# A change to a kernel

A Trainium2 kernel in raw Bass. Each change is traced through the code before it is run; then its result is given, and at the end why.

## The inputs

The reference program's inputs, by name, type and shape:

~~~text
x: float32 [50000, 256]
src: int32 [25000]
dst: int32 [25000]
edge_weight: float32 [25000]
L0_gnn_W: float32 [256, 256]
L1_gnn_W1: float32 [256, 1024]
L1_gnn_b1: float32 [1024]
L1_gnn_gamma: float32 [1024]
L1_gnn_beta: float32 [1024]
L1_gnn_W2: float32 [1024, 256]
L1_gnn_b2: float32 [256]
~~~

## The kernel

This version passes the check below. Parts that the changes do not touch are left out, as marked.

~~~python
def gnn_program(nc, x, src, dst, edge_weight, W, W1, b1, gamma, beta, W2, b2, out):
    from contextlib import ExitStack
    import concourse.bass as bass
    from concourse import mybir
    F32, F32R, I32 = mybir.dt.float32, mybir.dt.float32r, mybir.dt.int32
    ALU = mybir.AluOpType
    ACT = mybir.ActivationFunctionType
    P = 128
    N, D = x.shape
    E = src.shape[0]
    HID = W1.shape[1]
    KB = D // P
    MB = HID // P
# ... lines 14 to 16 left out
    GROUPS = COLS // QUAD
# ... lines 18 to 23 left out
    AHEAD = 4
    RING = (23, 8)
    LEAD = (25, 8)
    SPREAD = GROUPS - 4
    ROWS = 4
    CHUNK = P * ROWS
    FULL_CHUNKS = N // CHUNK
    TAIL_NODES = N - FULL_CHUNKS * CHUNK
    TAIL_ROWS = 3
    TAIL_P = TAIL_NODES // TAIL_ROWS
    assert TAIL_P * TAIL_ROWS == TAIL_NODES and TAIL_P <= P and TAIL_P % 16 == 0
    CHUNKS = FULL_CHUNKS + 1
# ... lines 36 to 39 left out
    COPY_PIECES = 10
    COPY_PARTS = 2500
# ... lines 42 to 47 stand in the diff
        return table[FULL_CHUNKS * CHUNK:N, :].rearrange("(p j) d -> p (j d)", j=TAIL_ROWS)
    with ExitStack() as ctx:
        def sb(name, shape, dt=F32):
            return ctx.enter_context(nc.sbuf_tensor(name, shape, dt))
        def sem(name):
            return ctx.enter_context(nc.semaphore(name))
# ... lines 54 to 58 left out
        before = sb("before", [P, P])
# ... lines 60 to 78 left out
        b2_bc = sb("b2_bc", [P, D])
# ... lines 80 to 82 left out
        bn_scale = sb("bn_scale", [P, MB])
        bn_std = sb("bn_std", [P, MB])
        bn_bias = sb("bn_bias", [P, MB])
        bn_mean = sb("bn_mean", [P, MB])
        def carve(arena, start, *shape):
            size = 1
            for n in shape:
                size *= n
            names = "abcd"[:len(shape)]
            flat = arena[:, start:start + size]
            tile = flat.rearrange(f"p ({' '.join(names)}) -> p {' '.join(names)}", **dict(zip(names, shape))) if len(shape) > 1 else flat
            return tile, start + size
        SLOT = QUAD * D
        LOADS = 4
# ... lines 97 to 103 left out
        BOTH_LAYERS = (RING[1] + 5) * SLOT + 2 * QUAD * QUAD * P + 2 * QUAD * P
# ... lines 105 to 112 left out
            "p (a x) -> p a x", a=QUAD)[:, :, 0:P] for s in range(2)]
        same_before = [carve(edge_same, 2 * QUAD * QUAD * P + s * QUAD * P, QUAD, P)[0] for s in range(2)]
# ... lines 115 to 154 stand in the diff
        counts = ps_a[:, 1, 0:QUAD * 2].rearrange("p (b t) -> p b t", t=2)[:, :, 0]
        ids_blank = sem("ids_blank")
# ... lines 157 to 205 left out
        gram_x_loaded = [sem(f"gram_x_loaded{s}") for s in range(LOADS)]
        gram_a_loaded = [sem(f"gram_a_loaded{s}") for s in range(LOADS)]
# ... lines 208 to 212 left out
        gram_used = sem("gram_used")
        bn_pe = sem("bn_pe")
# ... lines 215 to 227 stand in the diff
        hid_lo_ready = sem("hid_lo_ready")
        down_half = sem("down_half")
        down_done = sem("down_done")
        down_read = sem("down_read")
        out_ready = sem("out_ready")
        out_stored = [sem(f"out_stored{s}") for s in range(2)]
        out_retired = sem("out_retired")
# ... lines 235 to 252 left out
        def turns(eng, total, head, tail, step, loop=None, per=AHEAD):
# ... lines 254 to 268 left out
        def shape_of(n):
            return (TAIL_P, TAIL_ROWS) if isinstance(n, int) and n == CHUNKS - 1 else (P, ROWS)
        def has(n, ahead):
            return not isinstance(n, int) or n + ahead < CHUNKS
        def is_first(n):
            return isinstance(n, int) and n == 0
        def following(n, s, k):
            return n + 1, (s + 1) % LOADS, (k if s < LOADS - 1 else k + 1)
        def width(n):
# ... lines 278 to 283 stand in the diff
            step(0, 0, 0)
            def body(i):
                for u in range(1, LOADS + 1):
                    step(LOADS * i + u, u % LOADS, i + u // LOADS)
            if loop:
                loop(MAIN_PASSES, body)
            else:
                with eng.Fori(0, MAIN_PASSES) as i:
                    body(i)
            for n in range(MAIN_PASSES * LOADS + 1, CHUNKS):
                step(n, n % LOADS, n // LOADS)
        def chunk_schedule(eng, step, single=2):
# ... lines 296 to 300 left out
        def chunk_of(table, c):
            if isinstance(c, int) and c == CHUNKS - 1:
                return tail_chunk(table)
            return full_chunks(table)[bass.ds(c, 1), :, :].rearrange("c p e -> p (c e)")
        def tile_of(tile, c):
            p, j = shape_of(c)
            return tile[0:p, 0:j, :].rearrange("p j d -> p (j d)")
        @block.sync
        def _(sp):
            sp.sem_inc(out_retired, 2)
            def pieces(table):
# ... lines 312 to 351 left out
            def load_gram_agg(t):
                s = t.slot(LOADS)
                sp.dma_start(tile_of(agg_in[s], t.n), chunk_of(agg_table, t.n)).then_inc(gram_a_loaded[s], 16)
            def load_gram(t):
                if t.n_above(LOADS - 1):
                    sp.wait_ge(gram_h, t.n + 1)
# ... lines 358 to 360 left out
                load_gram_x(Turn(0, 0, c))
            sp.wait_ge(layers[1].retired, GROUPS + AHEAD)
# ... lines 363 to 404 stand in the diff
            pool.memset(gather_ids[1][:, :], 0).then_inc(ids_blank, 1)
            for t in (dump_ids, target_ids[0]):
# ... lines 407 to 443 left out
            for l in layers:
# ... lines 445 to 456 left out
                for t in range(GROUPS):
                    scatter(l, t)
                    if t < GROUPS - 1:
                        for op in range(gathers_before(l, t), gathers_before(l, t + 1)):
                            gather(l, op)
# ... lines 462 to 467 stand in the diff
                for p0, p1, cols in ((0, EVEN_ROWS, COLS), (EVEN_ROWS, FULL_EDGE_ROWS, COLS), (FULL_EDGE_ROWS, P, LAST_EDGES)):
                    act.dma_start(tile[p0:p1, 0:cols], ids[p0 * COLS:p0 * COLS + (p1 - p0) * cols].rearrange(
                        "(p c) -> p c", c=cols)).then_inc(loaded, 16)
# ... lines 471 to 544 left out
            def relu_norm(c, s, load):
                p, j = shape_of(c)
                for r in range(j):
                    ins = act.activation(relu_ln[s][0:p, r, :], x1_in[load][0:p, r, :], ACT.Relu,
                                         scale=norm_now[s][0:p, 0, r:r + 1], bias=norm_now[s][0:p, 1, r:r + 1])
# ... lines 550 to 556 left out
            def gram(t):
# ... lines 558 to 560 left out
                act.wait_ge(gram_h, t.n + LOADS + 1)
                act.wait_ge(gram_used, t.n + 1)
                p, j = shape_of(t.n)
                act.activation(gram_in[s][0:p, 0:j, 0, :], h[s][0:p, 0:j, :], ACT.Copy).then_inc(gram_hi, 1)
            gram_norm(Turn(0, 0, 0))
            turns(act, CHUNKS, 0, 4, gram)
            def prepare(n, s, k, half):
# ... lines 568 to 615 stand in the diff
                def __init__(self):
                    self.before, self.n = 0, 0
                def then(self, ins):
                    self.n += 1
                    ins.then_inc(dve_step, 1)
                    return self.n
                def wait(self, number=None):
                    dve.wait_ge(dve_step, self.before + (self.n if number is None else number))
# ... lines 624 to 684 left out
            def weigh_low(l, t):
                s, info = t.slot(2), info_now[t.slot(AHEAD)]
                for a in range(QUAD):
                    dve.wait_ge(l.rows_hi_ready, t.n * QUAD + a + 1)
                    ins = dve.scalar_tensor_tensor(rows_lo[s][:, a, :], normed[s][:, a, :], info[:, QUAD + a:QUAD + a + 1],
# ... lines 690 to 774 left out
            for l in layers:
# ... lines 776 to 782 left out
                SPLIT_AT = 8
                first = (1, SPLIT_AT)[l.n]
                for t in range(first):
# ... lines 786 to 797 stand in the diff
                        edge_step(l, Turn(i, l.ring, first + u))
# ... lines 799 to 804 left out
            chain.wait()
# ... lines 806 to 808 left out
            def pick_norm(c, s):
                dve.tensor_copy(norm_now[s][:, 0, :], node_rstd[:, bass.ds(c, 1), :].rearrange("p c j -> p (c j)"))
                dve.tensor_copy(norm_now[s][:, 1, :], node_shift[:, bass.ds(c, 1), :].rearrange("p c j -> p (c j)")).then_inc(norm_picked, 1)
# ... lines 812 to 822 left out
            def gram(t):
# ... lines 824 to 827 left out
                dve.tensor_tensor(gram_in[s][0:p, 0:j, 1, :], h[s][0:p, 0:j, :], gram_in[s][0:p, 0:j, 0, :].bitcast(F32),
                                  ALU.subtract).then_inc(gram_lo, 1)
            gram_add(Turn(0, 0, 0))
# ... lines 831 to 854 stand in the diff
            dve.scalar_tensor_tensor(mu_row[:, :], ps_a[:, 2, D:2 * D], 1.0 / N, gram_sum[:, :], ALU.mult,
                                     ALU.add).then_inc(bn_act, 1)
# ... lines 857 to 860 left out
            chain.wait()
# ... lines 862 to 864 left out
            chain.wait()
            chain.then(dve.scalar_tensor_tensor(cov[0][:, :], cov[0][:, :], 1.0 / N, ps_b[:, 1, 0:D], ALU.mult, ALU.subtract))
            dve.scalar_tensor_tensor(cov[1][:, P:D], cov[1][:, P:D], 1.0 / N, ps_b[:, 2, P:D], ALU.mult,
# ... lines 868 to 875 stand in the diff
                                  w1_f[:, i, :].rearrange("p (a n) -> p a n", a=2),
# ... lines 877 to 883 stand in the diff
            chain.then(dve.reciprocal(bn_scale[:, :], bn_std[:, :]))
            chain.wait()
            chain.then(dve.tensor_tensor(bn_scale[:, :], bn_scale[:, :], gamma_v, ALU.mult))
            chain.then(dve.tensor_tensor(bn_mean[:, :], b1_v, bn_mean[:, :], ALU.subtract))
            chain.wait()
# ... lines 889 to 939 stand in the diff
                pe.sem_inc(l.message_done, 2)
                pe.sem_inc(l.counted, 2)
            pe.sem_inc(gram_used, 2)
# ... lines 943 to 1013 left out
            def gram(t):
                s, p, j = t.slot(2), *shape_of(t.n)
                pe.wait_ge(gram_lo, t.n + 3)
                for r in range(j):
                    first = not t.per and t.n == 0 and r == 0
                    last = not t.per and t.n == CHUNKS - 1 and r == j - 1
# ... lines 1020 to 1035 left out
            pe.transpose(ps_b[:, 0, 0:P], cov[0][:, P:D], ident[:, :]).then_inc(bn_pe, 1)
# ... lines 1037 to 1042 left out
                ins.then_inc(bn_pe, 1)
            for m in range(MB):
# ... lines 1045 to 1075 stand in the diff
                    ins = pe.matmul(ps_b[:, 1, m:m + 1], w1_cov[:, 0, m * P:(m + 1) * P], ones[:, 0:1], start=True, stop=True)
# ... lines 1077 to 1097 stand in the diff
    from concourse import mybir
    from concourse.bass_utils import run_bass_kernel_spmd
# ... lines 1100 to 1110 left out
~~~

## The check

Each version is built for the chip and then run in the instruction-level simulator with its race detector on. The run must end, and the outputs must be finite and agree with the reference within bounds. A version can fail by a data race, a semaphore race, a deadlock, NaN or inf, wrong values, a read of memory that it has not written, or a refusal by the build. The simulator fills memory that was never written with NaN and refuses most reads of bytes that still belong to an earlier tile.

## Change 1, to the kernel above

~~~diff
--- before.py
+++ after.py
@@ -42,6 +42,7 @@
     assert N * D % (COPY_PIECES * COPY_PARTS) == 0
     x1_table = nc.dram_tensor("x1_table", (N + DUMP_ROWS, D), F32, kind="Internal").ap()
     agg_table = nc.dram_tensor("agg_table", (N + DUMP_ROWS, D), F32, kind="Internal").ap()
+    hT_table = nc.dram_tensor("hT_table", (D, CHUNK), F32, kind="Internal").ap()
     def full_chunks(table):
         return table[0:FULL_CHUNKS * CHUNK, :].rearrange("(c p j) d -> c p (j d)", p=P, j=ROWS)
     def tail_chunk(table):
@@ -115,40 +116,50 @@
         rows_hi = [carve(edge_rows, s * SLOT, QUAD, D)[0] for s in range(2)]
         rows_lo = [carve(edge_rows, (2 + s) * SLOT, QUAD, D)[0] for s in range(2)]
         summed_hi, summed_lo = (carve(edge_rows, 4 * SLOT + s * KB * QUAD * P, KB, QUAD * P)[0] for s in range(2))
-        HT_SIZE = KB * CHUNK
+        SQUARE = 32
+        BANDS = P // SQUARE
+        CB = D // SQUARE
+        HALF = CHUNK // 2
+        PAIRS = MB // 2
+        A11, A12, A22, S1, S2, S3, S4 = range(7)
+        B11, B22, B21, T1, T2, T3, T4 = range(7)
+        WEIGHT_PARTS, H_PARTS = 7, 7
+        HT_SIZE = H_PARTS * HALF
         late_r = sb("late_r", [P, 4 * HT_SIZE + 8 * CHUNK], F32R)
-        hT_hi = [carve(late_r, s * HT_SIZE, KB * CHUNK)[0] for s in range(2)]
-        hT_lo = [carve(late_r, (2 + s) * HT_SIZE, KB * CHUNK)[0] for s in range(2)]
+        hT_hi = [carve(late_r, s * HT_SIZE, HT_SIZE)[0] for s in range(2)]
+        hT_lo = [carve(late_r, (2 + s) * HT_SIZE, HT_SIZE)[0] for s in range(2)]
         hid_hi = [carve(late_r, 4 * HT_SIZE + m * CHUNK, CHUNK)[0] for m in range(4)]
         hid_lo = [carve(late_r, 4 * HT_SIZE + (4 + m) * CHUNK, CHUNK)[0] for m in range(4)]
         gram_in = [carve(late_r, s * ROWS * 2 * D, ROWS, 2, D)[0] for s in range(2)]
         late = sb("late", [P, BOTH_LAYERS - (4 * HT_SIZE + 8 * CHUNK)])
         agg_in = [carve(late, s * SLOT, ROWS, D)[0] for s in range(LOADS)]
+        t_f = carve(late, 2 * SLOT, 4 * HALF)[0]
+        hT_f = carve(late, 3 * SLOT, KB * CHUNK)[0]
         relu_ln = [carve(late, (4 + s) * SLOT, ROWS, D)[0] for s in range(2)]
-        h = [carve(late, (6 + s) * SLOT, ROWS, D)[0] for s in range(2)]
-        gram0, at = carve(late, 8 * SLOT, 2 * D)
+        p5_sb = carve(late, 5 * SLOT, HALF)[0]
+        gram0, at = carve(late, 6 * SLOT, 2 * D)
         gram1, at = carve(late, at, D + P)
-        gram_sum, at = carve(late, at, D)
-        mu_row, at = carve(late, at, D)
-        cov = [carve(late, at + k * D, D)[0] for k in range(KB)]
-        assert at + KB * D <= BOTH_LAYERS - (4 * HT_SIZE + 8 * CHUNK)
+        assert at <= BOTH_LAYERS - (4 * HT_SIZE + 8 * CHUNK)
         x1_rows = sb("x1_rows", [P, LOADS * SLOT])
         x1_in = [carve(x1_rows, s * SLOT, ROWS, D)[0] for s in range(LOADS)]
+        x1_out = x1_in[2:4]
         w1_f = sb("w1_f", [P, KB, HID])[:, :, :]
         w2_f = sb("w2_f", [P, MB, D])[:, :, :]
         w1_cov = w2_f.rearrange("p m d -> p (m d)").rearrange("p (k n) -> p k n", k=KB)
-        w1_hi = sb("w1_hi", [P, KB, HID], F32R)[:, :, :]
-        w1_lo = sb("w1_lo", [P, KB, HID], F32R)[:, :, :]
+        w1_mixed = w2_f.rearrange("p m d -> p (m d)").rearrange("p (f g n) -> p f g n", f=4, g=PAIRS)
+        w1_hi = sb("w1_hi", [P, WEIGHT_PARTS, PAIRS, P], F32R)[:, :, :, :]
+        w1_lo = sb("w1_lo", [P, WEIGHT_PARTS, PAIRS, P], F32R)[:, :, :, :]
         w2_hl = sb("w2_hl", [P, MB, 2, D], F32R)[:, :, :, :]
         node_std = sb("node_std", [P, CHUNKS, ROWS])
         node_rstd = sb("node_rstd", [P, CHUNKS, ROWS])
         node_shift = sb("node_shift", [P, CHUNKS, ROWS])
-        hid = [sb(f"hid{s}", [P, CHUNK])[:, :] for s in range(2)]
-        h_turned = [sb(f"h_turned{s}", [P, SLOT]) for s in range(2)]
-        hT_f = [sb(f"hT_f{s}", [P, KB * CHUNK]) for s in range(2)]
-        SQUARE = 32
-        BANDS = P // SQUARE
-        CB = D // SQUARE
+        hid_rows = sb("hid_rows", [P, 2 * CHUNK])
+        hid = [carve(hid_rows, s * CHUNK, CHUNK)[0] for s in range(2)]
+        gram_sum, mu_row, cov0, cov1 = (carve(hid_rows, s * D, D)[0] for s in range(4))
+        cov = [cov0, cov1]
+        h_rows = sb("h_rows", [P, 2 * SLOT])
+        h = [carve(h_rows, s * SLOT, ROWS, D)[0] for s in range(2)]
+        h_turned = carve(h_rows, SLOT, SLOT)[0]
         out_sb = [zeros[:, s * ROWS * D:(s + 1) * ROWS * D].rearrange("p (j d) -> p j d", j=ROWS) for s in range(2)]
         ps_a = ctx.enter_context(nc.psum_tensor("ps_a", [P, 4, 512], F32))
         ps_b = ctx.enter_context(nc.psum_tensor("ps_b", [P, 4, 512], F32))
@@ -215,13 +226,27 @@
         bn_act = sem("bn_act")
         bn_ready = sem("bn_ready")
         w12_split = sem("w12_split")
-        main_loaded = [sem(f"main_loaded{s}") for s in range(LOADS)]
+        main_loaded = [sem(f"main_loaded{s}") for s in range(2)]
+        x1_out_loaded = [sem(f"x1_out_loaded{s}") for s in range(2)]
         ln_ready = sem("ln_ready")
         h_ready = sem("h_ready")
         turned_ready = sem("turned_ready")
-        hT_loaded = [sem(f"hT_loaded{s}") for s in range(2)]
+        hT_stored = sem("hT_stored")
+        hT_loaded = sem("hT_loaded")
+        t1_ready = sem("t1_ready")
+        t2_ready = sem("t2_ready")
+        t_ready = sem("t_ready")
         hT_hi_ready = sem("hT_hi_ready")
         hT_lo_ready = sem("hT_lo_ready")
+        p5_done = sem("p5_done")
+        p5_taken = sem("p5_taken")
+        p1_done = sem("p1_done")
+        u2_seeded = sem("u2_seeded")
+        p6_done = sem("p6_done")
+        u2_read = sem("u2_read")
+        p7_done = sem("p7_done")
+        u3_read = sem("u3_read")
+        up_ready = sem("up_ready")
         up_done = sem("up_done")
         hid_ready = sem("hid_ready")
         hid_hi_ready = sem("hid_hi_ready")
@@ -278,6 +303,26 @@
             return shape_of(n)[1] * P
         def turn_of(s, k):
             return 2 * k + s // 2
+        def after_next(n, s, k):
+            return following(*following(n, s, k))
+        def quarters(i):
+            pair = ps_a[:, 2 * (i % 2):2 * (i % 2) + 2, :].rearrange("p t (v x) -> p (t v) x", v=2)
+            return pair
+        def band_rows(table, n):
+            if isinstance(n, int) and n == CHUNKS - 1:
+                start, whole = FULL_CHUNKS * CHUNK, TAIL_P // SQUARE
+                full = table[start:start + whole * SQUARE * TAIL_ROWS, :].rearrange("(a b q) d -> q b a d", a=whole, q=TAIL_ROWS)
+                rest = table[start + whole * SQUARE * TAIL_ROWS:N, :].rearrange("(a b q) d -> q b a d", a=1, q=TAIL_ROWS)
+                for q in range(TAIL_ROWS):
+                    yield full[q, :, :, :], slice(q * SQUARE, (q + 1) * SQUARE), slice(0, whole)
+                    yield rest[q, :, :, :], slice(q * SQUARE, q * SQUARE + TAIL_P % SQUARE), slice(whole, whole + 1)
+            else:
+                chunks = table[0:FULL_CHUNKS * CHUNK, :].rearrange("(c a b q) d -> c q b a d", a=BANDS, b=SQUARE, q=ROWS)
+                for q in range(ROWS):
+                    yield (chunks[bass.ds(n, 1), q, :, :, :].rearrange("c b a d -> b (c a) d"),
+                           slice(q * SQUARE, (q + 1) * SQUARE), slice(0, BANDS))
+        def moved_rows(n):
+            return 16 * (2 * TAIL_ROWS if isinstance(n, int) and n == CHUNKS - 1 else ROWS)
         def halves(j):
             return range(0, 2), range(2, j)
         def main_schedule(eng, step, loop=None):
@@ -363,42 +408,53 @@
             turns(sp, CHUNKS, LOADS, 4, load_gram)
             sp.wait_ge(gram_h, CHUNKS + LOADS)
             def load_main(n, s):
-                sp.dma_start(tile_of(x1_in[s], n), chunk_of(x1_table, n)).then_inc(main_loaded[s], 16)
-                sp.dma_start(tile_of(agg_in[s], n), chunk_of(agg_table, n)).then_inc(main_loaded[s], 16)
-            def turn_h(n, s, k):
-                s2 = s % 2
+                sp.dma_start(tile_of(x1_in[s % 2], n), chunk_of(x1_table, n)).then_inc(main_loaded[s % 2], 16)
+                sp.dma_start(tile_of(agg_in[s % 2], n), chunk_of(agg_table, n)).then_inc(main_loaded[s % 2], 16)
+            def load_x1_out(n, s):
+                for rows, parts, bands in band_rows(x1_table, n):
+                    sp.dma_start(x1_out[s % 2][parts, bands, :], rows).then_inc(x1_out_loaded[s % 2], 16)
+            def turn_h(n):
                 columns = width(n) // BANDS
                 sp.wait_ge(turned_ready, n + 1)
-                turned_in = h_turned[s2].rearrange("p (k c t) -> p k c t", k=KB, c=BANDS)
-                turned_out = hT_f[s2][:, 0:KB * width(n)].rearrange("p (k t) -> p k t", k=KB)
+                by_band = hT_table.rearrange("(c e) t -> e c t", e=SQUARE)
                 for a in range(BANDS):
-                    for c in range(BANDS):
-                        sp.dma_start(turned_out[c * SQUARE:(c + 1) * SQUARE, :, a * columns:(a + 1) * columns],
-                                     turned_in[a * SQUARE:(a + 1) * SQUARE, :, c, 0:columns]).then_inc(hT_loaded[s2], 16)
-            def load_and_store(n, s, k, load=True):
+                    rows = h_turned[a * SQUARE:(a + 1) * SQUARE, :].rearrange("e (c t) -> e c t", c=CB)
+                    sp.dma_start(by_band[:, :, a * columns:(a + 1) * columns], rows[:, :, 0:columns]).then_inc(hT_stored, 16)
+                sp.wait_ge(hT_stored, 16 * BANDS * n + 16 * BANDS)
+                sp.dma_start(hT_f[:, 0:KB * width(n)].rearrange("p (k t) -> p k t", k=KB),
+                             hT_table[:, 0:width(n)].rearrange("(k p) t -> p k t", p=P)).then_inc(hT_loaded, 16)
+            def store(n, s, k):
                 sp.wait_ge(out_ready, n + 1)
-                if load:
-                    load_main(n + LOADS, s)
-                sp.dma_start(chunk_of(out, n), tile_of(out_sb[s % 2], n)).then_inc(out_stored[s % 2], 16)
-                sp.wait_ge(out_stored[s % 2], 16 * turn_of(s, k) + 16)
+                for rows, parts, bands in band_rows(out, n):
+                    sp.dma_start(rows, out_sb[s % 2][parts, bands, :]).then_inc(out_stored[s % 2], 16)
+                if has(n, 2):
+                    load_x1_out(n + 2, s)
+                if has(n, 5):
+                    sp.wait_ge(h_ready, n + 4)
+                    load_main(n + 5, s + 5)
+                if has(n, 3):
+                    turn_h(n + 3)
+                sp.wait_ge(out_stored[s % 2], 16 * ROWS * turn_of(s, k) + moved_rows(n))
                 sp.sem_inc(out_retired, 1)
-            for n in range(LOADS):
+            load_main(0, 0)
+            load_main(1, 1)
+            turn_h(0)
+            load_x1_out(0, 0)
+            load_x1_out(1, 1)
+            for n in (2, 3):
+                sp.wait_ge(h_ready, n - 1)
                 load_main(n, n)
-            turn_h(0, 0, 0)
-            turn_h(1, 1, 0)
-            turn_h(2, 2, 0)
-            load_and_store(0, 0, 0)
-            STORE_PASSES = (CHUNKS - LOADS - 2) // LOADS
+            turn_h(1)
+            sp.wait_ge(h_ready, 3)
+            load_main(4, 4)
+            turn_h(2)
+            store(0, 0, 0)
+            STORE_PASSES = (CHUNKS - 1 - 5 - 1) // LOADS
             with sp.Fori(0, STORE_PASSES) as i:
                 for u in range(1, LOADS + 1):
-                    here = LOADS * i + u, u % LOADS, i + u // LOADS
-                    turn_h(*following(*following(*here)))
-                    load_and_store(*here)
+                    store(LOADS * i + u, u % LOADS, i + u // LOADS)
             for n in range(STORE_PASSES * LOADS + 1, CHUNKS):
-                here = n, n % LOADS, n // LOADS
-                if n + 2 < CHUNKS:
-                    turn_h(*following(*following(*here)))
-                load_and_store(*here, load=n + LOADS < CHUNKS)
+                store(n, n % LOADS, n // LOADS)
         @block.gpsimd
         def _(pool):
             dump_pattern = [[0, GROUPS], [1, QUAD]]
@@ -462,6 +518,39 @@
                         wait_message(l, t + 1)
                     pool.wait_ge(l.scattered[t % 2], (t // 2 + 1) * (16 * QUAD))
                     pool.sem_inc(l.retired, 1)
+            def add_agg(n, s, k):
+                p, j = shape_of(n)
+                pool.wait_ge(ln_ready, n + 1)
+                pool.wait_ge(main_loaded[s % 2], 32 * turn_of(s, k) + 32)
+                if not is_first(n):
+                    pool.wait_ge(turned_ready, n)
+                by_square = h[0].rearrange("p j d -> p (j d)").rearrange("p (c j e) -> p j c e", c=CB, e=SQUARE)
+                pool.tensor_tensor(by_square[0:p, 0:j, :, :],
+                                   relu_ln[0][0:p, 0:j, :].rearrange("p j (c e) -> p j c e", e=SQUARE),
+                                   agg_in[s % 2][0:p, 0:j, :].rearrange("p j (c e) -> p j c e", e=SQUARE), ALU.add).then_inc(h_ready, 1)
+            def mix_h(n):
+                half = width(n) // 2
+                b12, b11, b22, b21 = (hT_f[:, q * half:(q + 1) * half] for q in range(4))
+                t1, t2, t3, t4 = (t_f[:, q * half:(q + 1) * half] for q in range(4))
+                pool.wait_ge(hT_loaded, 16 * n + 16)
+                if not is_first(n):
+                    pool.wait_ge(hT_lo_ready, 2 * n)
+                pool.tensor_tensor(t1, b12, b11, ALU.subtract).then_inc(t1_ready, 1)
+                pool.tensor_tensor(t3, b22, b12, ALU.subtract)
+                pool.wait_ge(t1_ready, n + 1)
+                pool.tensor_tensor(t2, b22, t1, ALU.subtract).then_inc(t2_ready, 1)
+                pool.wait_ge(t2_ready, n + 1)
+                pool.tensor_tensor(t4, b21, t2, ALU.subtract).then_inc(t_ready, 1)
+            def main(n, s, k):
+                if has(n, 2):
+                    add_agg(*after_next(n, s, k))
+                if has(n, 1):
+                    mix_h(n + 1)
+            pool.wait_ge(gram_used, CHUNKS + 2)
+            add_agg(0, 0, 0)
+            add_agg(1, 1, 0)
+            mix_h(0)
+            main_schedule(pool, main)
         @block.scalar
         def _(act):
             def load_edges(tile, ids, loaded):
@@ -568,48 +657,70 @@
                 p, j = shape_of(n)
                 if half == 0:
                     act.wait_ge(norm_picked, CHUNKS + n + 1)
-                    act.wait_ge(main_loaded[s], 32 * k + 32)
+                    act.wait_ge(main_loaded[s % 2], 32 * turn_of(s, k) + 32)
+                    if not is_first(n):
+                        act.wait_ge(h_ready, n)
                 for r in halves(j)[half]:
-                    ins = act.activation(relu_ln[s % 2][0:p, r, :], x1_in[s][0:p, r, :], ACT.Relu,
+                    ins = act.activation(relu_ln[0][0:p, r, :], x1_in[s % 2][0:p, r, :], ACT.Relu,
                                          scale=norm_now[s % 2][0:p, 0, r:r + 1], bias=norm_now[s % 2][0:p, 1, r:r + 1])
                 if half == 1:
                     ins.then_inc(ln_ready, 1)
             act.wait_ge(gram_used, CHUNKS + 2)
             act.activation(gram0[:, :], ps_a[:, 0, :], ACT.Copy)
             act.activation(gram1[:, :], ps_a[:, 1, 0:D + P], ACT.Copy).then_inc(bn_act, 1)
-            def take_hT(n, s, k):
-                columns = KB * width(n)
-                act.wait_ge(hT_loaded[s % 2], 16 * BANDS * BANDS * (turn_of(s, k) + 1))
-                act.activation(hT_hi[s % 2][:, 0:columns], hT_f[s % 2][:, 0:columns], ACT.Copy).then_inc(hT_hi_ready, 1)
+            def take_hT(n, s):
+                half = width(n) // 2
+                act.wait_ge(hT_loaded, 16 * n + 16)
+                act.activation(hT_hi[s % 2][:, 0:T1 * half], hT_f[:, half:4 * half], ACT.Copy).then_inc(hT_hi_ready, 1)
+            def take_mixed(n, s):
+                half = width(n) // 2
+                act.wait_ge(t_ready, n + 1)
+                act.activation(hT_hi[s % 2][:, T1 * half:H_PARTS * half], t_f[:, 0:4 * half], ACT.Copy).then_inc(hT_hi_ready, 1)
             prepare(0, 0, 0, 0)
             prepare(0, 0, 0, 1)
             prepare(1, 1, 0, 0)
             prepare(1, 1, 0, 1)
-            take_hT(0, 0, 0)
+            take_hT(0, 0)
+            take_mixed(0, 0)
             act.wait_ge(bn_pe, 3 + KB)
             act.activation(bn_std[:, :], ps_b[:, 1, 0:MB], ACT.Sqrt, bias=eps_col[:, :]).then_inc(bn_act, 1)
+            def seed(n, i):
+                half = width(n) // 2
+                act.wait_ge(p1_done, PAIRS * n + i + 1)
+                act.activation(quarters(i)[:, 2, 0:half], quarters(i)[:, 0, 0:half], ACT.Copy).then_inc(u2_seeded, 1)
+            def relu_hidden(n, m):
+                w = width(n)
+                i, lower = m // 2, m % 2
+                act.wait_ge(up_done, MB * n + m + 1)
+                if m >= 2 or not is_first(n):
+                    act.wait_ge(hid_lo_ready, MB * n + m - 1)
+                from_ps = quarters(i)[:, 1:3, 0:w // 2] if lower else quarters(i)[:, 0:4:3, 0:w // 2]
+                act.activation(hid[m % 2][:, 0:w].rearrange("p (v x) -> p v x", v=2), from_ps, ACT.Relu,
+                               scale=bn_scale[:, m:m + 1], bias=bn_bias[:, m:m + 1]).then_inc(hid_ready, 1)
+                if m >= 4 or not is_first(n):
+                    act.wait_ge(down_done, MB * n + m - 3)
+                act.wait_ge(hid_ready, MB * n + m + 1)
+                act.activation(hid_hi[m % 4][:, 0:w], hid[m % 2][:, 0:w], ACT.Copy).then_inc(hid_hi_ready, 1)
             def main(n, s, k):
-                w = width(n)
-                if is_first(n):
-                    act.wait_ge(bn_ready, 1)
-                for m in range(MB):
-                    act.wait_ge(up_done, MB * n + m + 1)
-                    if m >= 2:
-                        act.wait_ge(hid_lo_ready, MB * n + m - 1)
-                    elif not (isinstance(n, int) and n == 0):
-                        act.wait_ge(hid_lo_ready, MB * n + m - 1)
-                    by_row = ps_a[:, 2 + m % 2, 0:w].rearrange("p (a r b) -> p r a b", a=BANDS, b=SQUARE)
-                    act.activation(hid[m % 2][:, 0:w].rearrange("p (r a b) -> p r a b", a=BANDS, b=SQUARE), by_row, ACT.Relu,
-                                   scale=bn_scale[:, m:m + 1], bias=bn_bias[:, m:m + 1]).then_inc(hid_ready, 1)
-                    if m >= 4 or not (isinstance(n, int) and n == 0):
-                        act.wait_ge(down_done, MB * n + m - 3)
-                    act.wait_ge(hid_ready, MB * n + m + 1)
-                    act.activation(hid_hi[m % 4][:, 0:w], hid[m % 2][:, 0:w], ACT.Copy).then_inc(hid_hi_ready, 1)
-                    if m in (3, 4) and has(n, 2):
-                        prepare(*following(*following(n, s, k)), m - 3)
-                    if m == 6 and has(n, 1):
-                        take_hT(*following(n, s, k))
+                for i in range(PAIRS):
+                    seed(n, i)
+                    if i == 2 and has(n, 1):
+                        take_hT(n + 1, s + 1)
+                    if i > 0:
+                        relu_hidden(n, 2 * i - 1)
+                    elif not is_first(n):
+                        relu_hidden(n - 1, MB - 1)
+                    if i == 0 and has(n, 2):
+                        prepare(*after_next(n, s, k), 1)
+                    if i == 2 and has(n, 1):
+                        take_mixed(n + 1, s + 1)
+                    if i == 3 and has(n, 3):
+                        prepare(*following(*after_next(n, s, k)), 0)
+                    relu_hidden(n, 2 * i)
+            prepare(2, 2, 0, 0)
+            act.wait_ge(bn_ready, 1)
             main_schedule(act, main)
+            relu_hidden(CHUNKS - 1, MB - 1)
         @block.vector
         def _(dve):
             class Chain:
@@ -786,12 +897,27 @@
                     edge_step(l, Turn(0, 0, t))
                 if l.n == 1:
                     dve.wait_ge(w12_loaded, 16 * 6)
-                    chain.then(dve.tensor_copy(w1_hi, w1_f))
                     chain.then(dve.tensor_copy(w2_hl[:, :, 0, :], w2_f))
                     chain.wait()
-                    dve.tensor_tensor(w1_lo, w1_f, w1_hi.bitcast(F32), ALU.subtract)
-                    dve.tensor_tensor(w2_hl[:, :, 1, :], w2_f, w2_hl[:, :, 0, :].bitcast(F32),
-                                      ALU.subtract).then_inc(w12_split, 1)
+                    chain.then(dve.tensor_tensor(w2_hl[:, :, 1, :], w2_f, w2_hl[:, :, 0, :].bitcast(F32), ALU.subtract))
+                    chain.wait()
+                    w1_block = w1_f.rearrange("p k (g h n) -> p k h g n", g=PAIRS, h=2)
+                    a11, a21, a12, a22 = (w1_block[:, kb, half, :, :] for kb in range(KB) for half in range(2))
+                    s1, s2, s3, s4 = (w1_mixed[:, f, :, :] for f in range(4))
+                    chain.then(dve.tensor_tensor(s1, a21, a22, ALU.add))
+                    chain.then(dve.tensor_tensor(s3, a11, a21, ALU.subtract))
+                    chain.wait()
+                    chain.then(dve.tensor_tensor(s2, s1, a11, ALU.subtract))
+                    chain.wait()
+                    chain.then(dve.tensor_tensor(s4, a12, s2, ALU.subtract))
+                    chain.wait()
+                    parts = ((A11, a11), (A12, a12), (A22, a22), (S1, s1), (S2, s2), (S3, s3), (S4, s4))
+                    for at, part in parts:
+                        chain.then(dve.tensor_copy(w1_hi[:, at, :, :], part))
+                    chain.wait()
+                    for at, part in parts:
+                        ins = dve.tensor_tensor(w1_lo[:, at, :, :], part, w1_hi[:, at, :, :].bitcast(F32), ALU.subtract)
+                    ins.then_inc(w12_split, 1)
                 passes = (0, (GROUPS - first - (AHEAD + 2)) // l.ring)[l.n]
                 def edge_pass(i):
                     for u in range(l.ring):
@@ -831,24 +957,18 @@
             turns(dve, CHUNKS, 0, 4, gram)
             pick_norm(0, 0)
             pick_norm(1, 1)
-            def hT_low(n, s):
-                columns = KB * width(n)
-                dve.wait_ge(hT_hi_ready, n + 1)
-                dve.tensor_tensor(hT_lo[s % 2][:, 0:columns], hT_f[s % 2][:, 0:columns], hT_hi[s % 2][:, 0:columns].bitcast(F32),
+            def hT_low(n, s, mixed):
+                half = width(n) // 2
+                blocks = slice(T1 * half, H_PARTS * half) if mixed else slice(0, T1 * half)
+                whole = t_f[:, 0:4 * half] if mixed else hT_f[:, half:4 * half]
+                dve.wait_ge(hT_hi_ready, 2 * n + (2 if mixed else 1))
+                dve.tensor_tensor(hT_lo[s % 2][:, blocks], whole, hT_hi[s % 2][:, blocks].bitcast(F32),
                                   ALU.subtract).then_inc(hT_lo_ready, 1)
-            def add_agg(n, s, k):
-                p, j = shape_of(n)
-                dve.wait_ge(ln_ready, n + 1)
-                dve.wait_ge(main_loaded[s], 32 * k + 32)
-                by_square = h[s % 2].rearrange("p j d -> p (j d)").rearrange("p (c j e) -> p j c e", c=CB, e=SQUARE)
-                dve.tensor_tensor(by_square[0:p, 0:j, :, :],
-                                  relu_ln[s % 2][0:p, 0:j, :].rearrange("p j (c e) -> p j c e", e=SQUARE),
-                                  agg_in[s][0:p, 0:j, :].rearrange("p j (c e) -> p j c e", e=SQUARE), ALU.add).then_inc(h_ready, 1)
-            def turn_squares(n, s, k):
+            def turn_squares(n):
                 dve.wait_ge(h_ready, n + 1)
-                if not (isinstance(n, int) and n < 2):
-                    dve.wait_ge(hT_loaded[s % 2], 16 * BANDS * BANDS * turn_of(s, k))
-                dve.transpose(h_turned[s % 2][:, :], h[s % 2].rearrange("p j d -> p (j d)")).then_inc(turned_ready, 1)
+                if not is_first(n):
+                    dve.wait_ge(hT_stored, 16 * BANDS * n)
+                dve.transpose(h_turned, h[0].rearrange("p j d -> p (j d)")).then_inc(turned_ready, 1)
             dve.wait_ge(gram_used, CHUNKS + 2)
             chain.then(dve.tensor_scalar(gram_sum[:, :], ps_a[:, 2, 0:D], 1.0 / N, None, ALU.mult))
             chain.wait()
@@ -868,8 +988,8 @@
                                      ALU.subtract).then_inc(bn_act, 1)
             dve.wait_ge(bn_pe, 2)
             dve.tensor_copy(cov[1][:, 0:P], ps_b[:, 0, 0:P]).then_inc(bn_act, 1)
-            add_agg(0, 0, 0)
-            turn_squares(0, 0, 0)
+            turn_squares(0)
+            pick_norm(2, 0)
             for i in range(KB):
                 dve.wait_ge(bn_pe, 3 + i)
                 dve.tensor_tensor(w1_cov[:, i, :].rearrange("p (a n) -> p a n", a=2),
@@ -877,7 +997,8 @@
                                   ps_a[:, 2 * i:2 * i + 2, :], ALU.mult).then_inc(bn_act, 1)
             dve.wait_ge(bn_act, 4 + KB)
             dve.tensor_tensor(w1_cov[:, 0, :], w1_cov[:, 0, :], w1_cov[:, 1, :], ALU.add).then_inc(bn_act, 1)
-            hT_low(0, 0)
+            hT_low(0, 0, False)
+            hT_low(0, 0, True)
             dve.wait_ge(bn_pe, 3 + KB)
             chain.then(dve.tensor_tensor(bn_mean[:, :], ps_b[:, 2, 0:MB], b1_v, ALU.add))
             dve.wait_ge(bn_act, 6 + KB)
@@ -889,51 +1010,79 @@
             chain.then(dve.tensor_tensor(bn_bias[:, :], bn_scale[:, :], bn_mean[:, :], ALU.mult))
             chain.wait()
             dve.tensor_tensor(bn_bias[:, :], bn_bias[:, :], beta_v, ALU.add).then_inc(bn_ready, 1)
-            def read_down(n, s):
-                p, j = shape_of(n)
-                dve.wait_ge(out_retired, n + 1)
-                for half, rows in enumerate(halves(j)):
-                    if half == 0:
-                        dve.wait_ge(down_half, n + 1)
-                    else:
-                        dve.wait_ge(down_done, MB * n + MB)
-                    r0, r1 = rows[0], rows[-1] + 1
-                    chain.then(dve.tensor_tensor(out_sb[s][0:p, r0:r1, :], ps_b[0:p, r0:r1, 0:D],
-                                                 b2_bc[0:p, :].rearrange("p (a d) -> p a d", a=1).to_broadcast([p, r1 - r0, D]), ALU.add))
-                    chain.wait()
-                    dve.tensor_tensor(out_sb[s][0:p, r0:r1, :], out_sb[s][0:p, r0:r1, :], ps_b[0:p, r0:r1, D:2 * D],
-                                      ALU.add).then_inc(down_read, 1)
-            def finish(n, s):
-                p, j = shape_of(n)
+            def take_p5(n, i):
+                half = width(n) // 2
+                dve.wait_ge(p5_done, PAIRS * n + i + 1)
+                dve.tensor_copy(p5_sb[:, 0:half], quarters(i)[:, 1, 0:half]).then_inc(p5_taken, 1)
+            def add_p5_to_u2(n, i):
+                half = width(n) // 2
+                dve.wait_ge(p5_taken, PAIRS * n + i + 1)
+                dve.wait_ge(p6_done, PAIRS * n + i + 1)
+                dve.tensor_tensor(quarters(i)[:, 3, 0:half], quarters(i)[:, 2, 0:half], p5_sb[:, 0:half], ALU.add).then_inc(u2_read, 1)
+            def add_p5_to_u3(n, i):
+                half = width(n) // 2
+                dve.wait_ge(p7_done, PAIRS * n + i + 1)
+                dve.tensor_tensor(quarters(i)[:, 1, 0:half], quarters(i)[:, 2, 0:half], p5_sb[:, 0:half], ALU.add).then_inc(u3_read, 1)
+            def hidden_low(n, m):
+                w = width(n)
+                dve.wait_ge(hid_hi_ready, MB * n + m + 1)
+                if m >= 4 or not is_first(n):
+                    dve.wait_ge(down_done, MB * n + m - 3)
+                dve.tensor_tensor(hid_lo[m % 4][:, 0:w], hid[m % 2][:, 0:w], hid_hi[m % 4][:, 0:w].bitcast(F32),
+                                  ALU.subtract).then_inc(hid_lo_ready, 1)
+            def read_down(n, s, half):
+                p = width(n) // BANDS
+                bands = slice(2 * half, 2 * half + 2)
+                if half == 0:
+                    dve.wait_ge(out_retired, n + 1)
+                    dve.wait_ge(down_half, n + 1)
+                else:
+                    dve.wait_ge(down_done, MB * n + MB)
+                chain.then(dve.tensor_tensor(out_sb[s % 2][0:p, bands, :], ps_b[0:p, bands, 0:D],
+                                             b2_bc[0:p, :].rearrange("p (a d) -> p a d", a=1).to_broadcast([p, 2, D]), ALU.add))
+                chain.wait()
+                dve.tensor_tensor(out_sb[s % 2][0:p, bands, :], out_sb[s % 2][0:p, bands, :], ps_b[0:p, bands, D:2 * D],
+                                  ALU.add).then_inc(down_read, 1)
+            def finish(n, s, k):
+                p = width(n) // BANDS
                 dve.wait_ge(down_read, 2 * n + 2)
-                dve.scalar_tensor_tensor(out_sb[s % 2][0:p, 0:j, :], out_sb[s % 2][0:p, 0:j, :], 0.0, x1_in[s][0:p, 0:j, :],
+                dve.wait_ge(x1_out_loaded[s % 2], 16 * ROWS * turn_of(s, k) + moved_rows(n))
+                dve.scalar_tensor_tensor(out_sb[s % 2][0:p, :, :], out_sb[s % 2][0:p, :, :], 0.0, x1_out[s % 2][0:p, :, :],
                                          ALU.max, ALU.add).then_inc(out_ready, 1)
+            def preceding(n, s, k):
+                return n - 1, (s - 1) % LOADS, (k if s > 0 else k - 1)
             def main(n, s, k):
-                w = width(n)
-                first = is_first(n)
-                if not first:
-                    read_down(n - 1, 1 - s % 2)
-                for m in range(MB):
-                    dve.wait_ge(hid_hi_ready, MB * n + m + 1)
-                    if m >= 4 or not first:
-                        dve.wait_ge(down_done, MB * n + m - 3)
-                    dve.tensor_tensor(hid_lo[m % 4][:, 0:w], hid[m % 2][:, 0:w], hid_hi[m % 4][:, 0:w].bitcast(F32),
-                                      ALU.subtract).then_inc(hid_lo_ready, 1)
-                    if m == 0 and has(n, 1):
-                        turn_squares(*following(n, s, k))
-                    if m == 2 and not first:
-                        finish(n - 1, (s - 1) % LOADS)
-                    if m == 4 and has(n, 3):
+                for i in range(PAIRS):
+                    before = not (is_first(n) and i == 0)
+                    last = (n, 2 * i) if i else (n - 1, MB)
+                    take_p5(n, i)
+                    if before:
+                        hidden_low(last[0], last[1] - 2)
+                    if i == 0 and has(n, 1):
+                        turn_squares(n + 1)
+                    if i == 1 and not is_first(n):
+                        read_down(n - 1, s - 1, 0)
+                    if i == 2 and has(n, 1):
+                        hT_low(n + 1, s + 1, False)
+                    if i == 3 and not is_first(n):
+                        finish(*preceding(n, s, k))
+                    add_p5_to_u2(n, i)
+                    if i == 1 and not is_first(n):
+                        read_down(n - 1, s - 1, 1)
+                    if before:
+                        hidden_low(last[0], last[1] - 1)
+                    add_p5_to_u3(n, i)
+                    if i == 0 and has(n, 3):
                         pick_norm(n + 3, (s + 1) % 2)
-                    if m == 6 and has(n, 1):
-                        hT_low(n + 1, s + 1)
-                    if m == 7 and has(n, 2):
-                        add_agg(*following(*following(n, s, k)))
-            add_agg(1, 1, 0)
-            pick_norm(2, 0)
+                    if i == 2 and has(n, 1):
+                        hT_low(n + 1, s + 1, True)
             main_schedule(dve, main, loop=lambda passes, body: looped(passes, 2 * LOADS, body))
-            read_down(CHUNKS - 1, (CHUNKS - 1) % 2)
-            finish(CHUNKS - 1, (CHUNKS - 1) % LOADS)
+            end = CHUNKS - 1, (CHUNKS - 1) % LOADS, (CHUNKS - 1) // LOADS
+            hidden_low(CHUNKS - 1, MB - 2)
+            hidden_low(CHUNKS - 1, MB - 1)
+            read_down(*end[0:2], 0)
+            read_down(*end[0:2], 1)
+            finish(*end)
         @block.tensor
         def _(pe):
             for l in layers:
@@ -1045,31 +1194,61 @@
                 for k in range(KB):
                     ins = pe.matmul(ps_b[:, 2, m:m + 1], w1_f[:, k, m * P:(m + 1) * P], mu_col[:, k:k + 1],
                                     start=(k == 0), stop=(k == KB - 1))
-            def up(n, s, m):
-                w = width(n)
-                if m == 0:
-                    pe.wait_ge(hT_lo_ready, n + 1)
-                if m >= 2 or not is_first(n):
-                    pe.wait_ge(hid_ready, MB * n + m - 1)
-                cols = slice(m * P, (m + 1) * P)
-                terms = [(w_part, h_part[s % 2], kb) for kb in range(KB)
-                         for w_part, h_part in ((w1_hi, hT_hi), (w1_hi, hT_lo), (w1_lo, hT_hi))]
-                for t, (w_part, h_part, kb) in enumerate(terms):
-                    ins = pe.matmul(ps_a[:, 2 + m % 2, 0:w], w_part[:, kb, cols], h_part[:, kb * w:(kb + 1) * w],
-                                    start=(t == 0), stop=(t == len(terms) - 1))
-                ins.then_inc(up_done, 1)
-            def down(n, m, half=None):
-                p, j = shape_of(n)
-                pe.wait_ge(hid_hi_ready, MB * n + m + 1)
-                pe.wait_ge(hid_lo_ready, MB * n + m + 1)
-                if m == 0 and not (isinstance(n, int) and n == 0):
-                    pe.wait_ge(down_read, 2 * n)
+            def product(n, s, i, number):
+                weight, part, to, first = {1: (A11, B11, 0, True), 2: (A12, B21, 0, False), 3: (S4, B22, 3, False),
+                                           4: (A22, T4, 2, False), 5: (S1, T1, 1, True), 6: (S2, T2, 2, False),
+                                           7: (S3, T3, 2, False)}[number]
+                half = width(n) // 2
+                cols = slice(part * half, (part + 1) * half)
+                terms = ((w1_hi, hT_hi), (w1_hi, hT_lo), (w1_lo, hT_hi))
+                for t, (w_part, h_part) in enumerate(terms):
+                    ins = pe.matmul(quarters(i)[:, to, 0:half], w_part[:, weight, i, :], h_part[s % 2][:, cols],
+                                    start=(first and t == 0), stop=(t == len(terms) - 1), skip_group_check=True)
+                return ins
+            def p5(n, s, i):
+                if i == 0:
+                    pe.wait_ge(hT_lo_ready, 2 * n + 2)
+                if i >= 2 or not is_first(n):
+                    pe.wait_ge(hid_ready, MB * n + 2 * i - 2)
+                product(n, s, i, 5).then_inc(p5_done, 1)
+            def p1(n, s, i):
+                product(n, s, i, 1).then_inc(p1_done, 1)
+            def p6_p2(n, s, i):
+                pe.wait_ge(u2_seeded, PAIRS * n + i + 1)
+                product(n, s, i, 6).then_inc(p6_done, 1)
+                product(n, s, i, 2)
+            def p7_p3(n, s, i):
+                pe.wait_ge(u2_read, PAIRS * n + i + 1)
+                product(n, s, i, 7).then_inc(p7_done, 1)
+                product(n, s, i, 3).then_inc(up_done, 1)
+            def p4(n, s, i):
+                pe.wait_ge(u3_read, PAIRS * n + i + 1)
+                product(n, s, i, 4).then_inc(up_done, 1)
+            def down(n, m, a):
+                p = width(n) // BANDS
+                if a == 0:
+                    pe.wait_ge(hid_hi_ready, MB * n + m + 1)
+                    pe.wait_ge(hid_lo_ready, MB * n + m + 1)
+                if m == 0 and a % 2 == 0 and not is_first(n):
+                    pe.wait_ge(down_read, 2 * n - 1 + a // 2)
                 w2 = w2_hl[:, m, :, :].rearrange("p t d -> p (t d)")
-                for r in (range(j) if half is None else halves(j)[half]):
-                    cols = slice(r * P, (r + 1) * P)
-                    pe.matmul(ps_b[:, r, :], hid_hi[m % 4][:, cols], w2, start=(m == 0), stop=(m == MB - 1), skip_group_check=True)
-                    ins = pe.matmul(ps_b[:, r, 0:D], hid_lo[m % 4][:, cols], w2[:, 0:D], start=False, stop=(m == MB - 1), skip_group_check=True)
-                ins.then_inc(down_half if half == 0 else down_done, 1)
+                at = (a if m % 2 else (a + 2) % BANDS) * p
+                pe.matmul(ps_b[0:p, a, :], hid_hi[m % 4][:, at:at + p], w2, start=(m == 0), stop=(m == MB - 1), skip_group_check=True)
+                ins = pe.matmul(ps_b[0:p, a, 0:D], hid_lo[m % 4][:, at:at + p], w2[:, 0:D], start=False, stop=(m == MB - 1),
+                                skip_group_check=True)
+                if a == BANDS - 1:
+                    ins.then_inc(down_done, 1)
+                elif m == MB - 1 and a == 1:
+                    ins.then_inc(down_half, 1)
+            def downs(n, i):
+                groups = {0: [(n - 1, 5), (n - 1, 6)], 1: [(n - 1, 7), (n, 0)], 2: [(n, 0), (n, 1), (n, 2)], 3: [(n, 3), (n, 4)]}[i]
+                for n_of, m in groups:
+                    if is_first(n) and m >= 5:
+                        continue
+                    for a in range(BANDS):
+                        if m == 0 and (a < 2) != (i == 1):
+                            continue
+                        yield n_of, m, a
             def column_sums():
                 pe.wait_ge(bn_act, 5 + KB)
                 for m in range(MB):
@@ -1077,21 +1256,39 @@
                 ins.then_inc(bn_pe, 1)
             column_sums()
             pe.wait_ge(w12_split, 1)
+            for t in (1, 3):
+                ins = pe.matmul(ps_a[:, t, :], w1_hi[:, 0, 0, :], w2_hl[:, 0, :, :].rearrange("p t d -> p (t d)"), start=True, stop=True)
+            ins.then_inc(up_ready, 1)
+            pe.wait_ge(up_ready, 1)
+            ORDER = ("5 1 dd 4 d 62 ddd 73 dd", "5 1 dddd 4 62 dd 73", "5 1 ddddd 4 d 62 dd 73 dd", "5 1 dd 4 d 62 ddd 73 dd")
             def main(n, s, k):
-                if not (isinstance(n, int) and n == 0):
-                    down(n - 1, MB - 2)
-                    down(n - 1, MB - 1, half=0)
-                up(n, s, 0)
-                if not (isinstance(n, int) and n == 0):
-                    down(n - 1, MB - 1, half=1)
-                up(n, s, 1)
-                for m in range(2, MB):
-                    up(n, s, m)
-                    down(n, m - 2)
+                for i in range(PAIRS):
+                    pieces = list(downs(n, i))
+                    for step in ORDER[i].split():
+                        if step == "5":
+                            p5(n, s, i)
+                        elif step == "1":
+                            p1(n, s, i)
+                        elif step == "62":
+                            p6_p2(n, s, i)
+                        elif step == "73":
+                            p7_p3(n, s, i)
+                        elif step == "4":
+                            if i > 0:
+                                p4(n, s, i - 1)
+                            elif not is_first(n):
+                                p4(n - 1, s - 1, PAIRS - 1)
+                        else:
+                            for piece in pieces[0:len(step)]:
+                                down(*piece)
+                            pieces = pieces[len(step):]
+                    for piece in pieces:
+                        down(*piece)
             main_schedule(pe, main)
-            down(CHUNKS - 1, MB - 2)
-            down(CHUNKS - 1, MB - 1, half=0)
-            down(CHUNKS - 1, MB - 1, half=1)
+            p4(CHUNKS - 1, CHUNKS - 1, PAIRS - 1)
+            for m in range(5, MB):
+                for a in range(BANDS):
+                    down(CHUNKS - 1, m, a)
 def kernel(x, src, dst, edge_weight, L0_gnn_W, L1_gnn_W1, L1_gnn_b1, L1_gnn_gamma, L1_gnn_beta, L1_gnn_W2, L1_gnn_b2):
     import numpy as np
     import concourse.bacc as bacc
~~~

### Trace

1. Hunks in order.
 - New DRAM scratch `hT_table`.
 - `late_r` holds seven parts per hT slot. `t_f` and `hT_f` overlay `agg_in[2:4]`, `p5_sb` overlays `relu_ln[1]`, `x1_out` is `x1_in[2:4]`, `w1_mixed` lies on `w2_f`, cov and sums lie on `hid_rows`, and `h_turned` is `h[1]`.
 - New semaphores; helpers `quarters` and `band_rows`.
 - SP: the turn goes through DRAM, with new store and load order.
 - Pool: `add_agg`, `mix_h`. ACT: `seed`, new relu order. DVE: weight mixes, `take_p5`, two adds, `hidden_low`.
 - PE: seven products per pair, `downs` by band, `ORDER`.

2. Does the algebra hold? `hT_f` holds (k, t), so its quarters are k0-first, k0-second, k1-first, k1-second, named b12, b11, b22, b21. First-half tokens are therefore column 2. Weights unpack kb0h0=a11, kb0h1=a21, kb1h0=a12, kb1h1=a22, with m=2g+h. S1=a21+a22, S2=S1-a11, S3=a11-a21, S4=a12-S2; T1=b12-b11, T2=b22-T1, T3=b22-b12, and T4=b21-T2, which turns Winograd's minus sign into plus. Quarter 0 = P1+P2 = C11, 3 = U2+P5+P3 = C12, 1 = U3+P5 = C22, 2 = U3+P4 = C21. Even m reads quarters 0 and 3, that is second then first half, and `(a + 2) % BANDS` undoes the swap. Odd m reads 1 and 2, already in order. The values agree.

3. Are the PSUM bits right? For i=0, quarters 0 and 1 are bank 0; 2 and 3 are bank 1. P5 starts bank 0 and finishes all three terms before P1 starts it again. P1's start clears bits, not quarter 1's data. P2 then adds on set bits. Quarters 2 and 3 are seeded by ACT and DVE, whose writes set no bits. The Trainium skill's PSUM page says a matmul without the first flag adds to engine-written data where the bit is set. `for t in (1, 3)` writes all 512 columns of banks 1 and 3 with start, and no later product starts there. The seeds survive.

4. Sizes, with SLOT=1024 (QUAD=4, D=256). HT_SIZE=7*256=1792, so `late_r` is 4*1792+4096=11264 words. BOTH_LAYERS=13*1024+4096+1024=18432, leaving 7168 for `late`; `at` ends at 6144+512+384=7040. The assert holds. Outside it w1_hi/lo grow by 12288 B and h_turned/hT_f/h_rows shrink by 8192 B, net +4096 B. The whole total cannot be formed from the printed lines.

5. Does the turn map nodes back? The 32-square transpose puts h[a*32+b, q, c*32+e] at partition a*32+e, column c*128+q*32+b. The stores send it to row c*32+e, column a*columns+q*32+b. Down's band a then has partition q*32+b, and `band_rows` uses (c a b q) with that order. In the tail three rows give columns=32*3, half=2*columns, p=columns. The partial band stays in its q*32 group, with unused lanes holding stale finite values that are never stored.

6. Could `hT_f` be reloaded under a reader? `turn_h(n+3)` follows `out_ready` n+1, set by finish(n) in DVE main(n+1) at i=3. There `hT_low(n+2, False)` and `hT_low(n+2, True)` ran at i=2, and the latter waits on `take_mixed`, after Pool's `t_ready`. All three readers are done. For chunk 1, `turned_ready` 2 comes after the prelude's `hT_low(0, True)`. `hT_table` is safe likewise: `turn_squares(n)` follows DVE's use of load n-1. Within one turn, `hT_stored` 64n+64 covers four full DMAs.

7. Do the loads reuse slots safely? `load_main(n + 5, ...)` waits `h_ready` n+4, the add of chunk n+3 in the same parity. ACT read x1 before `ln_ready`. The count 32*turn+32 needs two full DMAs. `load_x1_out(n + 2, s)` follows finish(n), and x1_out counts 64 per turn plus 96 for the tail. No two outstanding turns share a semaphore.

8. Can PE, ACT and DVE lock? At i=0: P5 waits `hid_ready` 8n-2, P1, then down m=5, whose low part was made in the previous i=3. P4 of the last pair waits `u3_read` from that pair. ACT seeds before relu(n-1,7), so P6 is released. DVE takes p5, makes low 6, adds U2 after P6, makes low 7, adds U3 after P7.
 At i=1: four downs of m=7 set `down_half`, and `read_down` half 0 runs before `add_p5_to_u2`. The `dd` for m=0 need `down_read` 2n-1 and low 0, both earlier in DVE order. At i=2 the five downs need low 1, made at i=1 after relu 1 following P4(0). Ten pieces match 5+1+2+2. relu 4's high copy needs down 0, complete by then. No cycle appears.

9. Does the SP chain lock? `read_down(n-1, ...)` needs `out_retired` n, so store(n-3). That store also waits `h_ready` n+1 and, through turn_h(n), `turned_ready` n+1, set in DVE main(n-1) at i=0. Pool's `add_agg(n)` needs `turned_ready` n and `ln_ready` n+1, from ACT main(n-2) at i=0. All precede main(n) at i=1.

10. Is any PSUM byte shared without order? P5 of pair i+2 waits for relu through 2i+1, freeing all four quarters. `p4` waits `u3_read`; the lower relu waits p4, so quarter 1 is written. `take_p5` copies quarter 1 before DVE itself rewrites it. Each DVE add has just one PSUM input, as VectorE requires.

11. Are banks shared? P1 writes quarter 0 while `take_p5` may read quarter 1, the same bank; P3 and `add_p5_to_u3` likewise meet in the odd bank. The PSUM page states that two engines on one bank × quadrant collide on the chip whatever the columns. The bytes are disjoint, so no value race follows; only a check by bank would object. This stays open: nothing printed shows the detector working by bank.

12. Aliases: `gram_in` under hT, `h[1]` under `h_turned` and gram's agg slots are all reused after `gram_used` or `gram_h`. `cov` under `hid` is last needed before `bn_ready`, which ACT awaits. The w2 low part is chained before `w1_mixed` overwrites `w2_f`.

13. Values, counts, lifetimes and waits close. The riskiest access is `take_p5` beside P1 in one bank; by bytes, P1 touches quarter 0 only, and `p5_done` orders the data read. The forecast is a pass, with a bank conflict as the main alternative.

Verdict before the run: it passes the check (chance of passing: 66 in 100).

### Result

The version failed with a data race.

~~~text
PsumBankConflict: PSUM bank conflict (core 0): DVE READ(ps_a) and the earlier PE WRITE(ps_a) both use PSUM bank 0, partitions 0-31, and nothing orders them: the earlier instruction is PE instruction #5341 and engine DVE is only synchronized with PE instructions through #5338.
Prior Instruction I-12412 :  PE Matmult out=[dt.float32@ps_a_set:[[2048, 128], [1, 256]]] in=[dt.float32r@late_r_set:[[11264, 128], [1, 256]], dt.float32r@w1_lo_set:[[3584, 128], [1, 128]]] start_tensor_calc=False stop_tensor_calc=True tile_size=(128, 128) tile_position=(0, 0)  update:S[p1_done]++1
Current Instruction I-10272 : DVE TensorCopy wait:S[p5_done]>=1 out=[dt.float32@late_set+5120:[[7168, 128], [1, 256]]] in=[dt.float32@ps_a_set+256:[[2048, 128], [1, 256]]]  update:S[p5_taken]++1
~~~

## Why change 1 failed

Another version passed the same check. Against the failing version:

~~~diff
--- before.py
+++ after.py
@@ -238,13 +238,10 @@
         t_ready = sem("t_ready")
         hT_hi_ready = sem("hT_hi_ready")
         hT_lo_ready = sem("hT_lo_ready")
-        p5_done = sem("p5_done")
-        p5_taken = sem("p5_taken")
         p1_done = sem("p1_done")
-        u2_seeded = sem("u2_seeded")
+        p1_p5_taken = sem("p1_p5_taken")
         p6_done = sem("p6_done")
         u2_read = sem("u2_read")
-        p7_done = sem("p7_done")
         u3_read = sem("u3_read")
         up_ready = sem("up_ready")
         up_done = sem("up_done")
@@ -684,14 +681,12 @@
             take_mixed(0, 0)
             act.wait_ge(bn_pe, 3 + KB)
             act.activation(bn_std[:, :], ps_b[:, 1, 0:MB], ACT.Sqrt, bias=eps_col[:, :]).then_inc(bn_act, 1)
-            def seed(n, i):
-                half = width(n) // 2
-                act.wait_ge(p1_done, PAIRS * n + i + 1)
-                act.activation(quarters(i)[:, 2, 0:half], quarters(i)[:, 0, 0:half], ACT.Copy).then_inc(u2_seeded, 1)
             def relu_hidden(n, m):
                 w = width(n)
                 i, lower = m // 2, m % 2
                 act.wait_ge(up_done, MB * n + m + 1)
+                if not lower:
+                    act.wait_ge(u3_read, PAIRS * n + i + 1)
                 if m >= 2 or not is_first(n):
                     act.wait_ge(hid_lo_ready, MB * n + m - 1)
                 from_ps = quarters(i)[:, 1:3, 0:w // 2] if lower else quarters(i)[:, 0:4:3, 0:w // 2]
@@ -703,7 +698,6 @@
                 act.activation(hid_hi[m % 4][:, 0:w], hid[m % 2][:, 0:w], ACT.Copy).then_inc(hid_hi_ready, 1)
             def main(n, s, k):
                 for i in range(PAIRS):
-                    seed(n, i)
                     if i == 2 and has(n, 1):
                         take_hT(n + 1, s + 1)
                     if i > 0:
@@ -1010,18 +1004,21 @@
             chain.then(dve.tensor_tensor(bn_bias[:, :], bn_scale[:, :], bn_mean[:, :], ALU.mult))
             chain.wait()
             dve.tensor_tensor(bn_bias[:, :], bn_bias[:, :], beta_v, ALU.add).then_inc(bn_ready, 1)
-            def take_p5(n, i):
+            def take_p1_p5(n, i):
                 half = width(n) // 2
-                dve.wait_ge(p5_done, PAIRS * n + i + 1)
-                dve.tensor_copy(p5_sb[:, 0:half], quarters(i)[:, 1, 0:half]).then_inc(p5_taken, 1)
+                dve.wait_ge(p1_done, PAIRS * n + i + 1)
+                if i > 0 or not is_first(n):
+                    dve.wait_ge(u3_read, PAIRS * n + i)
+                dve.tensor_copy(quarters(i)[:, 2, 0:half], quarters(i)[:, 0, 0:half])
+                dve.tensor_copy(p5_sb[:, 0:half], quarters(i)[:, 1, 0:half]).then_inc(p1_p5_taken, 1)
             def add_p5_to_u2(n, i):
                 half = width(n) // 2
-                dve.wait_ge(p5_taken, PAIRS * n + i + 1)
+                dve.wait_ge(p1_p5_taken, PAIRS * n + i + 1)
                 dve.wait_ge(p6_done, PAIRS * n + i + 1)
                 dve.tensor_tensor(quarters(i)[:, 3, 0:half], quarters(i)[:, 2, 0:half], p5_sb[:, 0:half], ALU.add).then_inc(u2_read, 1)
             def add_p5_to_u3(n, i):
                 half = width(n) // 2
-                dve.wait_ge(p7_done, PAIRS * n + i + 1)
+                dve.wait_ge(up_done, MB * n + 2 * i + 1)
                 dve.tensor_tensor(quarters(i)[:, 1, 0:half], quarters(i)[:, 2, 0:half], p5_sb[:, 0:half], ALU.add).then_inc(u3_read, 1)
             def hidden_low(n, m):
                 w = width(n)
@@ -1055,7 +1052,7 @@
                 for i in range(PAIRS):
                     before = not (is_first(n) and i == 0)
                     last = (n, 2 * i) if i else (n - 1, MB)
-                    take_p5(n, i)
+                    take_p1_p5(n, i)
                     if before:
                         hidden_low(last[0], last[1] - 2)
                     if i == 0 and has(n, 1):
@@ -1210,19 +1207,19 @@
                     pe.wait_ge(hT_lo_ready, 2 * n + 2)
                 if i >= 2 or not is_first(n):
                     pe.wait_ge(hid_ready, MB * n + 2 * i - 2)
-                product(n, s, i, 5).then_inc(p5_done, 1)
+                product(n, s, i, 5)
             def p1(n, s, i):
                 product(n, s, i, 1).then_inc(p1_done, 1)
             def p6_p2(n, s, i):
-                pe.wait_ge(u2_seeded, PAIRS * n + i + 1)
+                pe.wait_ge(p1_p5_taken, PAIRS * n + i + 1)
                 product(n, s, i, 6).then_inc(p6_done, 1)
                 product(n, s, i, 2)
             def p7_p3(n, s, i):
                 pe.wait_ge(u2_read, PAIRS * n + i + 1)
-                product(n, s, i, 7).then_inc(p7_done, 1)
+                product(n, s, i, 7)
                 product(n, s, i, 3).then_inc(up_done, 1)
             def p4(n, s, i):
-                pe.wait_ge(u3_read, PAIRS * n + i + 1)
+                pe.wait_ge(hid_ready, MB * n + 2 * i + 1)
                 product(n, s, i, 4).then_inc(up_done, 1)
             def down(n, m, a):
                 p = width(n) // BANDS
~~~

`p5` put `.then_inc(p5_done, 1)` on product 5, which writes quarter 1. For an even pair that is the upper half of bank 0. `p1` follows it on PE and writes quarter 0 of the same bank. `take_p5` waits only for `p5_done` before reading quarter 1, so it is ordered after PE #5338 but not after product 1's matmuls. #5341, the one with the `w1_lo` operand and the `p1_done` update, is the PE write the message names. The bytes are disjoint; the bank and partitions are not.

The deciding rule is the PSUM page's: two engines on one bank × quadrant collide whatever the columns, so order must be kept by bank. The message applies the same rule.

In the repair DVE waits for `p1_done` instead. PE's next write to that bank, product 2, comes after `p1_p5_taken`. The seed copy moves from ACT to DVE, so ACT no longer reads quarter 0 beside DVE. `up_done` replaces `p7_done`, the even relu waits for `u3_read`, and `p4` waits for that relu's `hid_ready`; these close the other same-bank pairs. This cures the ordering.

A chip is exposed to harm: the page measures `PSUM_COLLISION` and wrong reads for TensorE writes against VectorE reads at disjoint columns. DVE is released just as product 1 follows, so overlap is likely (not run).

The trace in hindsight. Step 11 found the pair, `take_p5` beside P1, and cited the right rule, then wrote "The bytes are disjoint, so no value race follows". The same page says colliding reads mostly return wrong data, disjoint columns included. Step 11 also left the pair open because "nothing printed shows the detector working by bank", yet by the page's rule the pair is a fault whether or not that is printed. Step 10 asked only about shared bytes, and step 13 repeated that `p5_done` orders the read. Step 13's claim that the waits close is therefore false.

Step 11's second pair, `add_p5_to_u3` beside P3, is real by the same rule. The passing version removes it by waiting for `up_done`. The list was also short: ACT's `seed` and DVE's `take_p5` both read bank 0 for an even pair with no mutual wait. The even relu reads the odd bank's quarter 3 while `add_p5_to_u3` reads quarter 2 there, and `p4` may write quarter 2 during that relu. The printed waits and `quarters` show each of these.

To carry over. When a change packs two accumulators into one PSUM bank, test every TensorE, ScalarE and VectorE pair by bank × quadrant. A semaphore raised on the first product does not cover the next product that PE issues into the same bank.
